# A change to a kernel

A Trainium2 kernel in raw Bass for eight cores. Each change is traced through the code before it is run; then its result is given, and at the end why.

## The inputs

From the reference program:

~~~python
kernel_name = 'mk_cond_resid_d2_seqx_r2_c8b920'
_drawn_inputs = setup_inputs
def setup_inputs(seed: int=0):
    np.random.seed(seed)
    _w = jnp.asarray
    def _rec_inputs():
        import jax
        import jax.numpy as jnp
        _rk = jax.random.key(seed)
        x = 7.22e-05 + 1 * jax.random.normal(jax.random.fold_in(_rk, 1), (8, 512, 1024), jnp.float32)
        _lenS = 512 - jax.random.randint(jax.random.fold_in(_rk, 7), (8,), 0, max(1, 512 // 4) + 1, jnp.int32)
        _lenS2 = 512 - jax.random.randint(jax.random.fold_in(_rk, 8), (8,), 0, max(1, 512 // 4) + 1, jnp.int32)
        cond_2048 = jax.random.bernoulli(jax.random.fold_in(_rk, 11), 0.5063, (8, 1024)).astype(jnp.float32)
        return (x, cond_2048)
    x, cond_2048 = _rec_inputs()
    def _L0_cond_setup():
        import jax, jax.numpy as jnp
        import numpy as np
        NH = 8
        NEG = -1e+30
        key = jax.random.key(seed)
        k1, k2, k3, k4 = jax.random.split(key, 4)
        B, D, T = (4, 512, 1024)
        x = jax.random.normal(k1, (B, D, T), dtype=jnp.float32)
        mask = jax.random.randint(k2, (B, T), 0, 2).astype(jnp.float32)
        lim = float(np.sqrt(6.0 / (D + D)))
        Wq = jax.random.uniform(k3, (D, D), dtype=jnp.float32, minval=-lim, maxval=lim)
        Wo = jax.random.uniform(k4, (D, D), dtype=jnp.float32, minval=-lim, maxval=lim)
        return {'x': x, 'mask': mask, 'Wq': Wq, 'Wo': Wo}
    _L0_cond_all = _L0_cond_setup()
    _L0_cond_in = {k: v for k, v in _L0_cond_all.items() if k in ('Wq', 'Wo')}
    del _L0_cond_all
    def _L1_cond_setup():
        import jax, jax.numpy as jnp
        import numpy as np
        key = jax.random.key(seed)
        k1, k2 = jax.random.split(key)
        B, T, C, K = (4, 2048, 1024, 4)
        x = jax.random.normal(k1, (B, T, C), dtype=jnp.float32)
        w = jax.random.normal(k2, (K, 1, C), dtype=jnp.float32) * 0.1
        return {'x': x, 'w': w}
    _L1_cond_all = _L1_cond_setup()
    _L1_cond_in = {k: v for k, v in _L1_cond_all.items() if k in ()}
    del _L1_cond_all
    return {'x': x, 'cond_2048': cond_2048, 'L0_cond_Wq': _L0_cond_in['Wq'], 'L0_cond_Wo': _L0_cond_in['Wo']}
def setup_inputs(seed=0):
    import zlib
    import numpy as np
    out = dict(_drawn_inputs(seed))
    spreads = {}
    factors = {}
    for name, (base, spread) in spreads.items():
        noise = np.random.default_rng([zlib.crc32(name.encode()), seed]).standard_normal(out[name].shape)
        drawn = base * np.exp(spread * noise) if base else spread * noise
        out[name] = jnp.asarray(drawn.astype(out[name].dtype))
    for name, factor in factors.items():
        out[name] = (out[name] * factor).astype(out[name].dtype)
    return out
~~~

## The kernel

This version passes the check below. Parts that the changes do not touch are left out, as marked.

~~~python
from contextlib import ExitStack
import concourse.bass as bass
from concourse import mybir
F32, F32R, F16, I32 = mybir.dt.float32, mybir.dt.float32r, mybir.dt.float16, mybir.dt.int32
ALU, ACT, AX = mybir.AluOpType, mybir.ActivationFunctionType, mybir.AxisListType
CORES, D, T, HEADS, TAPS = 8, 512, 1024, 8, 8
P = 128
DK = D // HEADS
DC = D // P
PAIRS = HEADS // 2
TT = T // P
SCALE = DK ** -0.5
NEG = -1e30
PAD = TAPS - 1
ROW = PAD + D + TAPS
BANK = 512
SHORT = 576
NT = 5
UNITS = NT * PAIRS
WIDE, HALF = NT * P, SHORT // 2
VALUE_TILES = (0, 1, 2), (3, 4)
X_PAIR, O_BANK, N_BANK, FIFTH = 4, 6, 7, BANK - P
KINDS = "T", "Q", "V", "S", "PA", "PV", "X", "R", "O", "W", "C", "F", "MEAN", "MB"
BIG = 3e38
# ... lines 25 to 38 stand in the diff
MADE_BY = 5 * (0,) + (2, 3, 4, 5, 6, 7, 8, 9, 10, 11, 12) + 4 * (12,)
STORES = 0, 7, 5, 6, 1, 2, 3, 4
GROUPS = (0, 1), (1, 3), (3, 5), (5, TT)
FOUND_BANKS = 3, 1, 3, 1
WARM = 2, 2, 3, 2
# ... lines 44 to 50 left out
S0, S1, X0, X1, O, N = SLOTS = range(6)
class Memory:
    pass
class Plan:
# ... lines 55 to 57 left out
        self.nq = max(b - a for a, b in blocks)
# ... lines 59 to 61 left out
        self.use, self.count, self.turn = {}, [0] * len(SLOTS), 0
        for i in range(nt):
            self._add(("T", i), (S0, S1, X0, X1)[i % 4])
        for key in self.opening():
# ... lines 66 to 69 left out
        self.beside = self._beside()
# ... lines 71 to 93 left out
    def _add(self, key, slot=None):
        if key[0] in ("DEN", "RB", "MB"):
# ... lines 96 to 106 left out
    def pieces(self, u):
        heads = [(0, 1)] if u < 2 else [(0,), (1,)]
# ... lines 109 to 113 left out
    def opening(self):
        maxima, following = ([("M", u, piece) for piece in self.pieces(u)] for u in range(2))
# ... lines 116 to 121 left out
    def _beside(self):
        nt, units = self.nt, range(len(self.units))
        beside = {(u, i, late): [] for u in units for i in range(nt) for late in range(2)}
# ... lines 125 to 142 left out
        before = [(at - 1, nt - 1, 1)] if at > 0 else []
# ... lines 144 to 174 left out
def wait(eng, sem, value):
    if value > 0:
        eng.wait_ge(sem, value)
# ... lines 178 to 210 left out
def setup_pool(nc, pool, m):
# ... lines 212 to 222 left out
    nc.gpsimd.memset(m.xg[:, :, 0:PAD], 0.0).then_inc(m.shapes_ready, 1)
# ... lines 224 to 226 left out
def setup_sync(nc, sp, m):
    sp.dma_start(m.mask[:], m.maskT).then_inc(m.mask_in, 16)
    sp.dma_start(m.wq_t[:], m.wqT.rearrange("(c p) n -> p c n", p=P)).then_inc(m.wq_in, 16)
    sp.wait_ge(m.rows_in[SHORT // P], 16)
# ... lines 231 to 240 left out
        last = nc.tensor.matmul(m.mean_sums[:, c:c + 1], m.mean_row[:, c * P:(c + 1) * P], m.ones[:, 0:1],
                                start=True, stop=True)
# ... lines 243 to 258 left out
        last = nc.tensor.matmul(pos[:, j + 1:TT + 1], m.ones_h[:], m.mask_wide[:, j:j + 1].to_broadcast([P, TT - j]),
                                start=False, stop=True, skip_group_check=True)
# ... lines 261 to 267 left out
def setup_scalar(nc, act, m):
    act.wait_ge(m.shapes_ready, 2)
    nc.scalar.activation(m.ident_r[:], m.ident[:], ACT.Copy).then_inc(m.ident_ready, 1)
    act.wait_ge(m.wq_in, 16)
    nc.scalar.activation(m.wq_hi[:], m.wq_t[:], ACT.Copy).then_inc(m.wq_high, 1)
def setup_vector(nc, dve, m, r):
    pos = m.banks[7]
    def ranges():
# ... lines 276 to 280 left out
        nc.vector.tensor_scalar(m.tail[:], m.token_f[:], m.at_least_one[:], NEG, ALU.is_ge,
                                ALU.mult).then_inc(m.ranges_ready, 1)
    nc.vector.memset(m.mask_wide[:, TT:TT + 1], 0.0)
    nc.vector.memset(f32(r.q_parts[:, :, :, SHORT:WIDE]), 0.0).then_inc(m.blanked, 1)
# ... lines 285 to 295 left out
    nc.vector.scalar_tensor_tensor(m.from_end[:], m.mask[:], -1.0, m.from_end[:], ALU.add,
                                   ALU.mult).then_inc(m.mirrored, 1)
# ... lines 298 to 306 left out
    take_indices(nc, dve, m, 0, m.banks[FOUND_BANKS[0]]).then_inc(m.indices, 1)
    for group in range(1, len(GROUPS) - 1):
        choose(nc, dve, m, group)
        take_indices(nc, dve, m, group, m.banks[FOUND_BANKS[group]]).then_inc(m.indices, 1)
def sum_rows(nc, pool, m, tiles):
    for j in tiles:
# ... lines 313 to 315 left out
        if j:
            total = m.xg[:, 0, PAD:PAD + D] if j == 1 else m.mean_row[:]
            nc.gpsimd.tensor_tensor(m.mean_row[:], total, m.xg[:, j, PAD:PAD + D], ALU.add).then_inc(m.rows_summed, 1)
# ... lines 319 to 321 left out
        last = nc.gpsimd.tensor_tensor(m.wo_lo[:, c, :], m.wo_t[:, c, :], f32(m.wo_hi[:, c, :]), ALU.subtract)
# ... lines 323 to 328 left out
def path_memory(nc, plan):
    r = Memory()
    nq = plan.nq
    with ExitStack() as ctx:
        def sb(name, shape, dt=F32):
            return ctx.enter_context(nc.sbuf_tensor(f"{name}_general", shape, dt))
# ... lines 335 to 338 left out
        r.prob = sb("prob", [P, plan.n_p, 2, nq])
# ... lines 340 to 345 left out
def tensor_program(nc, pe, m, r, plan):
    nt, half = plan.nt, plan.half
    last_unit = len(plan.units) - 1
    def claim(key):
        wait(pe, m.free[plan.slot(key)], plan.before(key))
        return m.psum[plan.slot(key)]
# ... lines 352 to 377 left out
    def projected(p):
        for a in range(2):
            pe.wait_ge(m.free[plan.slot(("Q", p, a))], plan.after(("Q", p, a)))
# ... lines 381 to 388 left out
    def maxima(u, piece):
        p, (i, a, heads) = plan.units[u][1], piece
        s = claim(("M", u, piece))
        pe.wait_ge(m.q_high, 2 * (p + 1))
        for hh in heads:
            rows = slice(hh * DK, (hh + 1) * DK)
            high = r.q_parts[rows, p, 1, :]
            last = nc.tensor.matmul(s[:, hh, 0:half] if len(heads) > 1 else first_bank(s)[:, 0:half],
                                    high[:, i * P:(i + 1) * P], high[:, a * half:(a + 1) * half], start=True, stop=True)
        filled(last, ("M", u, piece))
# ... lines 399 to 407 left out
    def scores(u, i):
# ... lines 409 to 416 left out
        for n in range(4):
            for hh in range(2):
                rows = slice(hh * DK, (hh + 1) * DK)
# ... lines 420 to 425 left out
    def context(u, i):
        qb, p = plan.units[u]
        nq = plan.blocks[qb][1] - plan.blocks[qb][0]
        if i == 0:
            claim(("O", u))
            pe.wait_ge(m.mean_taken, 1)
            if qb == 0:
                for a in range(2):
                    pe.wait_ge(m.free[plan.slot(("V", p, a))], plan.after(("V", p, a)))
        pe.wait_ge(m.free[plan.slot(("S", u, i))], plan.after(("S", u, i)))
        for hh in range(2):
# ... lines 437 to 449 left out
    def spread(u):
        nq = plan.width(u)
# ... lines 452 to 454 left out
        for i in range(n):
            cols = min(P, nq - i * P)
# ... lines 457 to 461 left out
    def output_rows(j, pairs):
        if pairs[0] == 0:
            claim(("W", j))
        w = bank(("W", j))
        for c in pairs:
            for n, (ct, wo) in enumerate(((r.xt_hi, m.wo_hi), (r.xt_lo, m.wo_hi), (r.xt_hi, m.wo_lo))):
                last = nc.tensor.matmul(w, ct[:, c, j * P:(j + 1) * P], wo[:, c, :],
                                        start=c == 0 and n == 0, stop=c == PAIRS - 1 and n == 2)
        if pairs[-1] == PAIRS - 1:
            filled(last, ("W", j))
# ... lines 472 to 481 left out
    def work(key):
# ... lines 483 to 498 left out
        elif key[0] == "W":
            if key[1] == 0:
                pe.wait_ge(m.ctx_low, PAIRS)
# ... lines 502 to 511 left out
    for key in plan.opening():
# ... lines 513 to 527 left out
    pe.wait_ge(m.ctx_low, last_unit)
# ... lines 529 to 534 left out
    pe.wait_ge(m.ctx_low, last_unit + 1)
    for n, j in enumerate(late):
        output_rows(j, range(PAIRS - 1 if n < 3 else 0, PAIRS))
def scalar_program(nc, act, m, r, plan):
# ... lines 539 to 544 left out
    def high_of_rows(i):
        s = first_bank(ready(("T", i)))
        nc.scalar.activation(r.xt_hi[:, :, i * P:(i + 1) * P], s.rearrange("p (c n) -> p c n", c=DC),
                             ACT.Copy).then_inc(m.t_high, 1)
    def high_of_projection(p, a):
        s = ready(("Q", p, a))
        nc.scalar.activation(r.q_parts[:, p, 1, a * half:(a + 1) * half], s[:, 0:half],
                             ACT.Copy).then_inc(m.q_high, 1)
    def copy_values(p, a):
        s = ready(("V", p, a))
        tiles = plan.value_tiles(a)
        drained(nc.scalar.activation(r.v[:, p, tiles[0] * P:(tiles[-1] + 1) * P], s[:, 0:len(tiles) * P], ACT.Copy),
                ("V", p, a))
    def shift(u, hh):
        s = ready(("SH", u, hh))
        row, n = hh * DK, len(plan.tiles(u)) * P
        if u > 1:
            act.wait_ge(m.full[plan.slot(("S", u - 2, nt - 1))], plan.after(("S", u - 2, nt - 1)))
        drained(nc.scalar.activation(r.shift[row:row + 1, u % 2, 0:n], s[row:row + 1, 0:n], ACT.Copy),
                ("SH", u, hh))
    def probabilities(u, i):
        qb = plan.units[u][0]
        nq = plan.blocks[qb][1] - plan.blocks[qb][0]
        s = ready(("S", u, i))
        step = u * nt + i
        if step >= plan.n_p:
            act.wait_ge(m.contexts, step - plan.n_p + 1)
            act.wait_ge(m.summed, plan.summed(*divmod(step - plan.n_p, nt)))
        drained(nc.scalar.activation(r.prob[:, step % plan.n_p, :, 0:nq], s[:, :, 0:nq], ACT.Exp,
                                     bias=m.tail[:, i:i + 1], scale=SCALE), ("S", u, i))
    def raw_context(u):
        qb = plan.units[u][0]
        nq = plan.blocks[qb][1] - plan.blocks[qb][0]
        act.wait_ge(m.contexts, plan.contexts(u, nt - 1))
        wait(act, m.ctx_low, u - 1)
        nc.scalar.activation(r.raw[:, u % 2, 0:nq], m.psum[O][:, 0:nq], ACT.Copy).then_inc(m.free[O], 1)
    def high_of_context(u):
        qb, p = plan.units[u]
        q0, q1 = plan.blocks[qb]
        act.wait_ge(m.free[N], plan.after(("RB", u)))
        nc.scalar.activation(r.xt_hi[:, p, q0:q1], r.raw[:, u % 2, 0:q1 - q0], ACT.Copy).then_inc(m.ctx_high, 1)
    def mean_values():
        act.wait_ge(m.mean_summed, 1)
        nc.scalar.activation(m.xbar[:], m.mean_sums, ACT.Copy, scale=1.0 / T).then_inc(m.channel_mean, 1)
        act.wait_ge(m.mean_projected, 1)
        nc.scalar.activation(m.mean_hi[:], m.mean_column, ACT.Copy).then_inc(m.mean_high, 1)
    def mean_row():
        s = ready(("MB",))
        drained(nc.scalar.activation(m.mean_row[:], s, ACT.Copy), ("MB",))
    def extra(i):
        if i == 0:
            act.wait_ge(m.wq_low, DC)
            act.wait_ge(m.wo_low, 1)
            act.wait_ge(m.full[N], plan.after(("MB",)))
            act.wait_ge(m.free[N], plan.after(("MB",)))
# ... lines 600 to 621 left out
    nc.scalar.activation(m.wo_hi[:], m.wo_t[:], ACT.Copy).then_inc(m.wo_high, 1)
    for key in plan.opening():
# ... lines 624 to 637 left out
def vector_program(nc, dve, m, r, plan):
# ... lines 639 to 645 left out
    def low_of_rows(i):
        s = first_bank(ready(("T", i)))
        dve.wait_ge(m.t_high, i + 1)
        cols = slice(i * P, (i + 1) * P)
        drained(nc.vector.tensor_tensor(r.xt_lo[:, :, cols], s.rearrange("p (c n) -> p c n", c=DC),
                                        f32(r.xt_hi[:, :, cols]), ALU.subtract), ("T", i))
    def low_of_projection(p, a):
# ... lines 653 to 655 left out
        drained(nc.vector.tensor_tensor(low, s[:, 0:half], f32(high), ALU.subtract), ("Q", p, a))
# ... lines 657 to 659 left out
    def maxima(u, piece):
        i, a, heads = piece
        first = plan.tiles(u)[0]
        s = ready(("M", u, piece))
        s = s[:, :, 0:half] if len(heads) > 1 else first_bank(s)[:, 0:half].rearrange("p (o n) -> p o n", o=1)
        drained(nc.vector.tensor_reduce(r.neg_max[:, u % 2, a, heads[0]:heads[-1] + 1, i - first], s, AX.X,
                                        ALU.max, negate=True), ("M", u, piece))
        if piece == plan.pieces(u)[-1]:
            n = len(plan.tiles(u))
            for done in plan.pieces(u)[-2:]:
                dve.wait_ge(m.free[plan.slot(("M", u, done))], plan.after(("M", u, done)))
            if u > 1:
                for hh in range(2):
                    last = ("SH", u - 2, hh)
                    dve.wait_ge(m.full[plan.slot(last)], plan.after(last))
            nc.vector.tensor_tensor(r.neg_row[:, u % 2, 0:2 * n].rearrange("p (h i) -> p h i", h=2),
                                    r.neg_max[:, u % 2, 0, :, 0:n], r.neg_max[:, u % 2, 1, :, 0:n],
                                    ALU.min).then_inc(m.maxima_taken, 1)
# ... lines 678 to 683 left out
    def normalise(u):
        nq = plan.width(u)
        s = ready(("RB", u))
        dve.wait_ge(m.free[O], plan.after(("O", u)))
        raw = r.raw[:, u % 2, 0:nq]
        drained(nc.vector.tensor_tensor(raw, raw, s[:, 0:nq], ALU.mult), ("RB", u))
    def low_of_context(u):
        qb, p = plan.units[u]
        q0, q1 = plan.blocks[qb]
        dve.wait_ge(m.ctx_high, u + 1)
        nc.vector.tensor_tensor(r.xt_lo[:, p, q0:q1], r.raw[:, u % 2, 0:q1 - q0], f32(r.xt_hi[:, p, q0:q1]),
                                ALU.subtract).then_inc(m.ctx_low, 1)
    def add_attended(j):
        x, w = m.xg[:, j, PAD:PAD + D], first_bank(ready(("W", j)))
        dve.wait_ge(m.extra_added, j + 1)
        drained(nc.vector.scalar_tensor_tensor(x, w, m.valid[:, j:j + 1], x, ALU.mult, ALU.add), ("W", j))
    def conv_step(j, what):
        n = plan.conv_index[j, what]
        x, y = m.xg[:, j, PAD:PAD + D], m.y[:, j, :]
        wait(dve, m.conv, n)
        if what == "add":
            add_attended(j)
        elif what == 0:
            dve.wait_ge(m.free[plan.slot(("W", j))], plan.after(("W", j)))
# ... lines 708 to 710 left out
        else:
            tap = what - 1
            ins = nc.vector.scalar_tensor_tensor(y, m.xg[:, j, tap:tap + D],
# ... lines 714 to 739 left out
    take_indices(nc, dve, m, len(GROUPS) - 1, m.banks[FOUND_BANKS[-1]]).then_inc(m.indices, 1)
# ... lines 741 to 746 left out
    nc.vector.tensor_scalar(m.last_tap[:], m.xg[:, :, ROW - 1], 1.0, None, ALU.add).then_inc(m.taps_ready, 1)
    dve.wait_ge(m.taps_ready, 1)
    for key in plan.opening():
# ... lines 750 to 761 left out
def gpsimd_program(nc, pool, m, r, plan):
# ... lines 763 to 770 left out
    def add_extra(i):
        pool.wait_ge(m.extra_made, i + 1)
        to = m.xg[:, i, PAD:PAD + D]
        nc.gpsimd.tensor_tensor(to, to, m.y[:, plan.buffer(i), :], ALU.add).then_inc(m.extra_added, 1)
# ... lines 775 to 778 left out
    pool.wait_ge(m.free[N], plan.after(("MB",)))
# ... lines 780 to 783 left out
    for u, (qb, _) in enumerate(plan.units):
        nq = plan.blocks[qb][1] - plan.blocks[qb][0]
        total = r.prob_sum[:, u % plan.n_s, :, 0:nq]
        for i in range(1, nt):
            step = u * nt + i
            if i == 1:
                pool.wait_ge(m.free[plan.slot(("S", u, 0))], plan.after(("S", u, 0)))
# ... lines 791 to 796 left out
            pool.wait_ge(m.free[plan.slot(("S", u, i))], plan.after(("S", u, i)))
            nc.gpsimd.tensor_tensor(total, first, r.prob[:, step % plan.n_p, :, 0:nq], ALU.add).then_inc(m.summed, 1)
# ... lines 799 to 803 left out
    pool.wait_ge(m.stored, 16 * TT)
def unit(n):
    return divmod(n, PAIRS)
def joint(n):
# ... lines 808 to 828 stand in the diff
            for p, n in enumerate(units):
                beside[n] = beside.get(n, []) + [(("W", t, p), (N_BANK,) if p == 0 else None)]
        self.units = []
# ... lines 832 to 842 stand in the diff
            for key, regions in row:
# ... lines 844 to 856 stand in the diff
    def _add(self, key, regions):
        key = key[:2] if key[0] in ("W", "C") else key
        if regions is None:
            return
        self.index[key] = self.counts.get(key[0], 0)
        self.counts[key[0]] = self.index[key] + 1
        self.banks[key] = regions
# ... lines 864 to 870 stand in the diff
        def sb(name, shape, dt=F32):
            return ctx.enter_context(nc.sbuf_tensor(f"{name}_short", shape, dt))
        r.xt_hi, r.xt_lo = sb("xt_hi", [P, DC, WIDE], F32R), sb("xt_lo", [P, DC, WIDE], F32R)
        r.q_parts = sb("q_parts", [P, PAIRS, 2, WIDE], F32R)
        r.v = sb("v", [P, PAIRS, WIDE])
        r.prob = sb("prob", [P, 2, 2, SHORT])
        r.turned, r.fifth = sb("turned", [P, 2, (NT - 1) * P]), sb("fifth", [P, 2, 2, P])
        r.ctx_hi, r.ctx_lo = sb("ctx_hi", [P, 2, PAIRS, P], F32R), sb("ctx_lo", [P, 2, PAIRS, P], F32R)
# ... lines 879 to 885 stand in the diff
        r.attended_mean = sb("attended_mean", [P, DC])
        r.tap_diag = [sb("tap_diag", [P, TAPS, P], F32R)]
    return r
def late_memory(nc, m, r):
    with ExitStack() as ctx:
        def sb(name, shape, dt=F32):
            return ctx.enter_context(nc.sbuf_tensor(f"{name}_late", shape, dt))
        r.rows_hi = [sb(f"rows_hi{n}", [P, PAD + D], F32R) for n in range(len(TENSOR_TILES))]
        r.rows_lo = [sb(f"rows_lo{n}", [P, PAD + D], F32R) for n in range(len(TENSOR_TILES))]
        r.tap_diag += [sb(f"tap_diag{n}", [P, TAPS, P], F32R) for n in range(1, len(TENSOR_TILES))]
def short_tensor(nc, pe, m, r, order):
    def claim(key):
        for k in order.prior[key]:
            pe.wait_ge(m.taken[k[0]], order.done(k))
        return m.banks[order.banks[key][0]]
    def taken(key):
        pe.wait_ge(m.taken[key[0]], order.done(key))
    def made(ins, key):
        ins.then_inc(m.made[key[0]], 1)
    def turn(out, rows):
        return nc.tensor.matmul(out, rows, m.ident[:], start=True, stop=True, is_transpose=True)
# ... lines 907 to 913 left out
    def project(p, a):
        q = claim(("Q", p, a))
        cols = slice(a * HALF, (a + 1) * HALF)
        if p == 0:
            pe.wait_ge(m.t_high, 3 if a == 0 else NT)
# ... lines 919 to 929 left out
    def values(p, a):
        v = claim(("V", p, a))
        taken(("Q", p, 1))
        pe.wait_ge(m.ident_ready, 1)
        pe.wait_ge(m.blanked, 1)
        for n, i in enumerate(VALUE_TILES[a]):
            for part in (1, 0):
                last = nc.tensor.matmul(v[:, n * P:(n + 1) * P], r.q_parts[:, p, part, i * P:(i + 1) * P],
                                        m.ident_r[:], start=part == 1, stop=part == 0)
# ... lines 939 to 950 stand in the diff
                keys = slice(a * HALF, (a + 1) * HALF)
                flags = {"start": term == 0, "stop": term == 2}
                if joint(n):
                    last = nc.tensor.matmul(s[:, a, 0:HALF], r.last_queries[:, p, own, :],
                                            r.q_parts[:, p, other, keys], **flags)
                else:
                    for hh in range(2):
                        rows = slice(hh * DK, (hh + 1) * DK)
                        last = nc.tensor.matmul(m.pairs[hh][:, a, 0:HALF], r.q_parts[rows, p, own, t * P:(t + 1) * P],
                                                r.q_parts[rows, p, other, keys], **flags)
        made(last, ("S", n))
    def turn_probabilities(key):
        kind, n = key
        s = claim(key)
        hh = 1 if kind == "PV" else 0
        pe.wait_ge(m.exps, exps_to(n) if joint(n) or hh else exps_to(n) - 1)
        for i in range(NT - 1):
# ... lines 968 to 978 stand in the diff
        if joint(n):
            last = turn(s[:, P:2 * P], r.recip[:, n % 2, 0:1].to_broadcast([P, P]))
        else:
            for hh in range(2):
                last = nc.tensor.matmul(s[hh * DK:(hh + 1) * DK, P:2 * P],
                                        r.recip[:, n % 2, hh:hh + 1].to_broadcast([P, DK]), m.ident[:],
                                        start=True, stop=True)
        made(last, ("R", n))
    def context(n):
        t, p = unit(n)
        s = claim(("O", n))
        if t == 0:
            taken(("V", p, 1))
        taken(("PA", n))
        if not joint(n):
            taken(("PV", n))
        pe.wait_ge(m.fifth_taken, n + 1)
# ... lines 996 to 1001 stand in the diff
                    probs, out = turned[rows, 0, heads], s[heads, 0:DK]
                else:
                    probs, out = turned[rows, hh, :], s[heads, 0:P]
                last = nc.tensor.matmul(out, r.v[rows, p, i * P + hh * DK:i * P + (hh + 1) * DK], probs,
                                        start=i == 0, stop=i == NT - 1)
        made(last, ("O", n))
    def output_rows(j, pairs):
        if pairs[0] == 0:
            claim(("W", j))
        w = m.banks[order.banks["W", j][0]]
        for p in pairs:
            pe.wait_ge(m.ctx_low, j * PAIRS + p + 1)
            pe.wait_ge(m.wo_high, p + 1)
            pe.wait_ge(m.wo_low, p + 1)
            for n, (ct, wo) in enumerate(((r.ctx_hi, m.wo_hi), (r.ctx_lo, m.wo_hi), (r.ctx_hi, m.wo_lo))):
                last = nc.tensor.matmul(w, ct[:, j % 2, p, :], wo[:, p, :],
                                        start=p == 0 and n == 0, stop=p == PAIRS - 1 and n == 2)
        if pairs[-1] == PAIRS - 1:
            made(last, ("W", j))
    def convolve_part(j, part):
        turn = TENSOR_TILES.index(j)
        if part:
            pe.wait_ge(m.rows_low, turn + 1)
            rows = r.rows_lo[turn]
        else:
            claim(("C", j))
            pe.wait_ge(m.taps_spread, (turn + 1) * TAPS)
            pe.wait_ge(m.rows_high, turn + 1)
            rows = r.rows_hi[turn]
        first = from_column(j)
        y = m.banks[order.banks["C", j][0]][:, first:D]
        for tap in range(TAPS):
# ... lines 1034 to 1050 left out
    def work(key):
        if key[0] == "T":
            transpose_rows(key[1])
        elif key[0] == "Q":
            project(*key[1:])
        elif key[0] == "V":
            values(*key[1:])
        elif key[0] == "S":
# ... lines 1059 to 1064 stand in the diff
            context(key[1])
        elif key[0] == "MEAN":
            mean_values()
        elif key[0] == "MB":
            mean_row()
        elif key[0] == "W":
            output_rows(key[1], [key[2]])
        elif key[0] == "C":
            convolve_part(*key[1:])
        elif key[0] == "F":
            search(nc, pe, m, len(GROUPS) - 1, claim(key))
    idle_products(nc, m, WARM[-1])
    for key in order.opening:
        work(key)
    for n in range(UNITS):
# ... lines 1080 to 1092 stand in the diff
    next_product = [0]
    def made(key):
        act.wait_ge(m.made[key[0]], order.done(key))
        return m.banks[order.banks[key][0]]
    def taken(ins, key):
        ins.then_inc(m.taken[key[0]], 1)
    def high_of_rows(i):
        s = made(("T", i))
        nc.scalar.activation(r.xt_hi[:, :, i * P:(i + 1) * P], s.rearrange("p (c n) -> p c n", c=DC),
                             ACT.Copy).then_inc(m.t_high, 1)
    def high_of_projection(p, a):
        s = made(("Q", p, a))
        nc.scalar.activation(r.q_parts[:, p, 1, a * HALF:(a + 1) * HALF], s[:, 0:HALF],
                             ACT.Copy).then_inc(m.q_high, 1)
    def copy_values(p, a):
        s, tiles = made(("V", p, a)), VALUE_TILES[a]
        taken(nc.scalar.activation(r.v[:, p, tiles[0] * P:(tiles[-1] + 1) * P], s[:, 0:len(tiles) * P], ACT.Copy),
              ("V", p, a))
    def probabilities(n):
        for hh in range(1 if joint(n) else 2):
            act.wait_ge(m.maxima_taken, exps_to(n) if joint(n) else exps_to(n) - 1 + hh)
            s = m.pairs[order.pair(n) + hh]
# ... lines 1115 to 1136 stand in the diff
            nc.scalar.activation(m.x_by_channel[:, c, :], m.x_by_channel[:, c, :], ACT.Copy, scale=1.0 / T,
                                 accum_out=r.xbar[:, c:c + 1]).then_inc(m.channel_mean, 1)
    def high_of_wo(c):
        act.wait_ge(m.wo_in, 16)
        nc.scalar.activation(m.wo_hi[:, c, :], m.wo_t[:, c, :], ACT.Copy).then_inc(m.wo_high, 1)
    def mean_row():
        s = made(("MB",))
        taken(nc.scalar.activation(m.mean_row[:], s, ACT.Copy), ("MB",))
    def spread_tap(turn, tap):
        j = TENSOR_TILES[turn]
        act.wait_ge(m.taps_ready, 1)
# ... lines 1148 to 1150 left out
    def high_of_attended(j):
        act.wait_ge(m.taken["W"], order.done(("W", j)))
        cols = slice(from_column(j), PAD + D)
        nc.scalar.activation(r.rows_hi[TENSOR_TILES.index(j)][:, cols], m.xg[:, j, cols],
                             ACT.Copy).then_inc(m.rows_high, 1)
    def product(n):
        j, tap = MADE[n]
        if n == 0:
            act.wait_ge(m.taps_ready, 1)
            act.wait_ge(m.taken["MB"], 1)
        if n >= PRODUCTS:
            act.wait_ge(m.extra_added, EXTRAS.index(MADE[n - PRODUCTS]) + 1)
        rows, factor = ((m.mean_row[:], m.invalid[:, j:j + 1]) if tap is None else
                        (m.xg[:, j, tap:tap + D], m.xg[:, j, PAD + D + tap:PAD + D + tap + 1]))
        nc.scalar.activation(r.product[:, n % PRODUCTS, :], rows, ACT.Copy, scale=factor).then_inc(m.extra_made, 1)
    def last_product(j):
        act.wait_ge(m.extra_added, EXTRAS.index((j, None)) + 1)
# ... lines 1168 to 1175 left out
    def copy_convolved(j):
        s = made(("C", j))
        cols = slice(from_column(j), D)
        taken(nc.scalar.activation(m.y[:, j, cols], s[:, cols], ACT.Copy), ("C", j))
    def work(key):
        if key[0] == "Q":
            high_of_projection(*key[1:])
        elif key[0] == "V":
            copy_values(*key[1:])
        elif key[0] == "MB":
# ... lines 1186 to 1201 stand in the diff
            for c in range(2):
                high_of_wo(2 * WO_AT.index(n) + c)
        products_to(MADE_BY[n])
        for turn, at in enumerate(SPREAD_AT):
            if at <= n < at + 3:
                for tap in range(3 * (n - at), min(3 * (n - at) + 3, TAPS)):
                    spread_tap(turn, tap)
        for j, at in ATTENDED_AT.items():
            if n == at:
# ... lines 1211 to 1219 stand in the diff
    copy_convolved(NT - 1)
def short_vector(nc, dve, m, r, order):
    next_step = [0]
    def made(key):
        dve.wait_ge(m.made[key[0]], order.done(key))
        return m.banks[order.banks[key][0]]
    def taken(ins, key):
        ins.then_inc(m.taken[key[0]], 1)
    def low_of_rows(i):
        s = made(("T", i))
        dve.wait_ge(m.t_high, i + 1)
        cols = slice(i * P, (i + 1) * P)
        taken(nc.vector.tensor_tensor(r.xt_lo[:, :, cols], s.rearrange("p (c n) -> p c n", c=DC),
                                      f32(r.xt_hi[:, :, cols]), ALU.subtract), ("T", i))
    def low_of_projection(p, a):
        s = made(("Q", p, a))
        dve.wait_ge(m.q_high, order.done(("Q", p, a)))
        low, high = (r.q_parts[:, p, n, a * HALF:(a + 1) * HALF] for n in range(2))
        taken(nc.vector.tensor_tensor(low, s[:, 0:HALF], f32(high), ALU.subtract), ("Q", p, a))
    def last_queries(p):
        dve.wait_ge(m.taken["Q"], order.done(("Q", p, 1)))
        dve.wait_ge(m.blanked, 2)
        for hh in range(2):
            rows = slice(hh * DK, (hh + 1) * DK)
            nc.vector.tensor_copy(r.last_queries[rows, p, :, hh * DK:(hh + 1) * DK],
                                  f32(r.q_parts[rows, p, :, (NT - 1) * P:SHORT])).then_inc(m.last_ready, 1)
# ... lines 1246 to 1254 left out
    def maxima(n, hh):
        dve.wait_ge(m.made["S"], n + 1)
        s = m.pairs[order.pair(n) + hh][:, :, 0:HALF]
        nc.vector.tensor_tensor_reduce(s, s, r.mask_row[:].rearrange("p (a k) -> p a k", a=2), -SCALE, BIG, ALU.add,
                                       ALU.min, r.neg_max[:, n % 2, hh:hh + 1]).then_inc(m.maxima_taken, 1)
    def invert(n):
        heads = slice(0, 1 if joint(n) else 2)
        dve.wait_ge(m.exps, exps_to(n))
        nc.vector.reciprocal(r.recip[:, n % 2, heads], r.sums[:, n % 2, heads]).then_inc(m.inverted, 1)
    def copy_spread(n):
# ... lines 1265 to 1283 stand in the diff
        dve.wait_ge(m.extra_added, EXTRAS.index((j, None)) + 1)
        taken(nc.vector.scalar_tensor_tensor(x, w, m.valid[:, j:j + 1], x, ALU.mult, ALU.add), ("W", j))
    def low_of_attended(j):
        turn = TENSOR_TILES.index(j)
        dve.wait_ge(m.taken["W"], order.done(("W", j)))
        dve.wait_ge(m.rows_high, turn + 1)
        cols = slice(from_column(j), PAD + D)
        nc.vector.tensor_tensor(r.rows_lo[turn][:, cols], m.xg[:, j, cols], f32(r.rows_hi[turn][:, cols]),
                                ALU.subtract).then_inc(m.rows_low, 1)
    def conv_step(j, tap):
        cols = from_column(j) or D
        x, y = m.xg[:, j, PAD:PAD + cols], m.y[:, j, 0:cols]
        if tap == PAD:
            if j < NT:
                dve.wait_ge(m.taken["W"], order.done(("W", j)))
            else:
                dve.wait_ge(m.extra_added, EXTRAS.index((j, None)) + 1)
            dve.wait_ge(m.taken["MB"], 1)
            dve.wait_ge(m.wo_low, DC)
            ins = nc.vector.tensor_scalar(y, x, m.last_tap[:, j:j + 1], None, ALU.mult)
        else:
            dve.wait_ge(m.conv, CONV_STEPS.index((j, tap - 1 if tap else PAD)) + 1)
            ins = nc.vector.scalar_tensor_tensor(y, m.xg[:, j, tap:tap + cols],
# ... lines 1307 to 1313 left out
    def work(key):
        if key[0] == "Q":
            low_of_projection(*key[1:])
        elif key[0] == "F":
            taken(take_indices(nc, dve, m, len(GROUPS) - 1, m.banks[order.banks[key][0]]), key)
    low_of_wq(nc, dve, m)
    nc.vector.tensor_scalar(r.mask_row[:], m.order_h[:, 0:SHORT], m.rank[:, TT:TT + 1], NEG, ALU.is_ge,
                            ALU.mult).then_inc(m.chain, 1)
    for i in range(NT):
        low_of_rows(i)
    for key in order.opening:
# ... lines 1325 to 1335 stand in the diff
            if n == at + 1:
                low_of_attended(j)
        conv_to(CONV_BY[n][0])
        for key in order.units[n]:
# ... lines 1340 to 1346 left out
        if PAIRS <= n < 2 * PAIRS:
            last_queries(n - PAIRS)
        if n == TAPS_AT:
            for j in range(TT):
                dve.wait_ge(m.rows_in[j], 16)
            dve.wait_ge(m.shapes_ready, 3)
            nc.vector.tensor_scalar(m.last_tap[:], m.xg[:, :, ROW - 1], 1.0, None,
# ... lines 1354 to 1365 stand in the diff
    conv_to(CONV_TAIL[1])
    normalise(UNITS - 1)
    low_of_context(UNITS - 1)
    add_attended(NT - 1)
    low_of_attended(NT - 1)
    conv_to(len(CONV_STEPS))
def short_gpsimd(nc, pool, m, r, order):
# ... lines 1373 to 1375 left out
    def store(j):
        if j in TENSOR_TILES:
            pool.wait_ge(m.taken["C"], order.done(("C", j)))
            if from_column(j):
                pool.wait_ge(m.conv, CONV_STEPS.index((j, PAD - 1)) + 1)
        elif j in POOL_TILES:
            pool.wait_ge(m.extra_added, EXTRAS.index((j, PAD - 1)) + 1)
        else:
            pool.wait_ge(m.conv, CONV_STEPS.index((j, PAD - 1)) + 1)
        scatter(j)
    def low_of_wo_chunk(c):
        pool.wait_ge(m.wo_high, c + 1)
        nc.gpsimd.tensor_tensor(m.wo_lo[:, c, :], m.wo_t[:, c, :], f32(m.wo_hi[:, c, :]),
                                ALU.subtract).then_inc(m.wo_low, 1)
    def extra(n):
# ... lines 1391 to 1396 stand in the diff
        if tap:
            pool.wait_ge(m.extra_added, n)
        if (j, tap) in MADE:
            made = MADE.index((j, tap))
            pool.wait_ge(m.extra_made, made + 1)
            more = r.product[:, made % PRODUCTS, :]
        else:
            more = m.mean_row[:]
        to = x if tap is None else y
        ins = nc.gpsimd.tensor_tensor(to, to, more, ALU.add)
        ins.then_inc(m.extra_added, 1)
    pool.wait_ge(m.taken["F"], 1)
# ... lines 1409 to 1416 left out
def cond_attn_conv(nc, x_rows, x, maskT, wqT, woT, wo, out):
    with ExitStack() as ctx:
        def sb(name, shape, dt=F32):
            return ctx.enter_context(nc.sbuf_tensor(name, shape, dt))
# ... lines 1421 to 1431 left out
        m.xg = sb("xg", [P, TT, ROW])
# ... lines 1433 to 1442 left out
        m.x_by_channel, m.wo_by_row = sb("x_by_channel", [P, DC, T]), sb("wo_by_row", [P, DC, D])
# ... lines 1444 to 1447 left out
        m.pairs = [s[:] for s in two]
        m.banks = [s[:, a, :] for s in two for a in range(2)] + [s[:, :] for s in one]
# ... lines 1450 to 1461 left out
        m.ctx_high, m.ctx_low, m.maxima_taken = sem("ctx_high"), sem("ctx_low"), sem("maxima_taken")
        m.contexts, m.summed, m.conv = sem("contexts"), sem("summed"), sem("conv")
        m.stored, m.zeroed, m.taps_ready = sem("stored"), sem("zeroed"), sem("taps_ready")
        m.mean_projected, m.mean_taken = sem("mean_projected"), sem("mean_taken")
        m.mean_high = sem("mean_high")
        m.extra_made, m.extra_added, m.last_products = sem("extra_made"), sem("extra_added"), sem("last_products")
        m.normalised = sem("normalised")
        m.taps_spread, m.rows_high, m.blanked = sem("taps_spread"), sem("rows_high"), sem("blanked")
        m.made = {kind: sem(f"made_{kind}") for kind in KINDS}
# ... lines 1471 to 1477 stand in the diff
        m.full, m.free = sems("full", len(SLOTS)), sems("free", len(SLOTS))
        with ExitStack() as early:
            def early_sb(name, shape, dt=F32):
                return early.enter_context(nc.sbuf_tensor(name, shape, dt))
            m.choice = early_sb("choice", [P, TT, T], F16)
            m.order_i, m.order_h = early_sb("order_i", [P, T], I32), early_sb("order_h", [P, T], F16)
            m.before = early_sb("before", [P, P], F16)
# ... lines 1485 to 1530 left out
~~~

## The check

Each version is built for the chip and then run in the instruction-level simulator with its race detector on. The run must end, and the outputs must be finite and agree with the reference within bounds. A version can fail by a data race, a semaphore race, a deadlock, NaN or inf, wrong values, a read of memory that it has not written, or a refusal by the build. The simulator fills memory that was never written with NaN and refuses most reads of bytes that still belong to an earlier tile.

## Change 1, to the kernel above

~~~diff
--- before.py
+++ after.py
@@ -25,14 +25,15 @@
 CHAIN = 3
 TENSOR_TILES, POOL_TILES = (0, 2, 4), (7,)
 MEANS_AT, WO_AT, TAPS_AT, ATTENDED_AT = (0, 1), (3, 4), 5, {0: 7, 2: 15}
-OUTPUT_AT = (5, 5, 6, 6), (10, 10, 11, 11), (13, 13, 14, 14), (17, 17, 17, 17)
+OUTPUT_AT = (5, 5, 6, 6), (10, 10, 11, 11), (13, 13, 14, 14), (17, 17, 17, 17), (19,)
 ADD_AT = 7, 12, 15, 18
 TAP_ORDER = (PAD,) + tuple(range(PAD))
 CONV_STEPS = [(j, tap) for tap in TAP_ORDER for j in (5, 6)] + [(j, tap) for j in (1, 3, 4) for tap in TAP_ORDER]
-CONV_BY = 6 * ((0, 0),) + ((1, 2), (2, 4), (5, 6), (7, 9), (11, 12), (14, 16), (16, 17), (18, 19), (20, 21), (21, 22),
-                           (22, 23), (24, 24), (26, 27), (28, 30))
-CONV_TAIL = 31, 32
-EXTRAS = [(j, None) for j in (0, 5, 6, 1, 7, 2)] + [(7, tap) for tap in range(PAD)] + [(3, None), (4, None)]
+CONV_BY = 6 * ((0, 0),) + ((0, 2), (2, 4), (5, 6), (7, 9), (11, 12), (14, 16), (16, 17), (18, 19), (20, 21), (21, 22),
+                           (22, 23), (24, 24), (24, 26), (26, 29))
+CONV_TAIL = 30, 32
+FIRST_COLUMN = 160
+EXTRAS = [(j, None) for j in (5, 0, 6, 1, 7, 2)] + [(7, tap) for tap in range(PAD)] + [(3, None), (4, None)]
 SPREAD_AT = 5, 10, 14
 MADE = [(j, tap) for j, tap in EXTRAS if j < NT or tap is not None]
 PRODUCTS = 3
@@ -808,21 +809,25 @@
     return n >= (NT - 1) * PAIRS
 def exps_to(n):
     return 2 * (n + 1) if not joint(n) else 2 * (NT - 1) * PAIRS + n + 1 - (NT - 1) * PAIRS
+def scores_in(n):
+    return 2 * (n % 2), 2 * (n % 2) + 1
+def joint_scores(n):
+    return [k for k in ((n, n + 1) if n == (NT - 1) * PAIRS else (n + 1,)) if k < UNITS]
 def from_column(j):
-    return D // 2 if j == NT - 1 else 0
+    return FIRST_COLUMN if j == NT - 1 else 0
 class Order:
     def __init__(self):
         self.index, self.banks, self.prior = {}, {}, {}
         self.counts, self.holder = {}, {}
         self.opening = [(("T", 0), (0,)), (("T", 1), (2,)), (("T", 2), (4,)), (("T", 3), (5,)), (("T", 4), (O_BANK,)),
-                        (("Q", 0, 0), (N_BANK,)), (("Q", 0, 1), (4,)), (("Q", 1, 0), (5,))]
-        beside = {0: [(("Q", 1, 1), (O_BANK,)), (("V", 0, 0), (N_BANK,)), (("V", 0, 1), (4,))],
+                        (("Q", 0, 0), (N_BANK,)), (("Q", 0, 1), (4,))]
+        beside = {0: [(("Q", 1, 0), (5,)), (("Q", 1, 1), (O_BANK,)), (("V", 0, 0), (N_BANK,)), (("V", 0, 1), (4,))],
                   1: [(("Q", 2, 0), (N_BANK,)), (("Q", 2, 1), (O_BANK,)), (("V", 1, 0), (N_BANK,)),
                       (("V", 1, 1), (4,))],
                   2: [(("Q", 3, 0), (N_BANK,)), (("Q", 3, 1), (4,)), (("V", 2, 0), (N_BANK,)), (("V", 2, 1), (5,)),
                       (("MEAN",), (N_BANK,))],
                   3: [(("V", 3, 0), (4,)), (("V", 3, 1), (5,)), (("F",), (4,))],
-                  4: [(("MB",), (N_BANK,))],
+                  5: [(("MB",), (X_PAIR + 1,))],
                   8: [(("C", 0, 0), (N_BANK,))], 9: [(("C", 0, 1), None)],
                   16: [(("C", 2, 0), (N_BANK,)), (("C", 2, 1), None)]}
         for t, units in enumerate(OUTPUT_AT):
@@ -832,11 +837,18 @@
         for key, regions in self.opening:
             self._add(key, regions)
         for n in range(UNITS):
-            row = [(("S", n), (0, 1, 2, 3) if not joint(n) else (2 * (n % 2), 2 * (n % 2) + 1))]
+            row = []
+            if joint(n):
+                row += self._probabilities(n - 1) if joint(n - 1) else []
+                row += [(("S", k), scores_in(k)) for k in joint_scores(n)[:1]]
+            else:
+                row += [(("S", n), (0, 1, 2, 3))]
             if n > 1:
                 row += [(("O", n - 2), (O_BANK,))]
-            if n:
+            if n and not joint(n - 1):
                 row += self._probabilities(n - 1)
+            if joint(n):
+                row += [(("S", k), scores_in(k)) for k in joint_scores(n)[1:]]
             row += beside.get(n, [])
             if n:
                 row += [(("R", n - 1), (O_BANK,))]
@@ -844,13 +856,13 @@
                 self._add(key, regions)
             self.units.append([key for key, _ in row])
         n = UNITS - 1
-        for key, regions in [(("O", n - 1), (O_BANK,)), (("PA", n), (X_PAIR,)), (("R", n), (1,)),
-                             (("W", NT - 1), (N_BANK,)), (("O", n), (3,)), (("C", NT - 1), (0,))]:
+        for key, regions in self._probabilities(n) + [
+                (("O", n - 1), (O_BANK,)), (("R", n), (1,)), (("O", n), (3,)), (("C", NT - 1), (0,))]:
             self._add(key, regions)
         self.opening = [key for key, _ in self.opening]
     def _probabilities(self, n):
         if joint(n):
-            return [(("PA", n), (X_PAIR,))]
+            return [(("PA", n), (X_PAIR,)), (("X", n), (X_PAIR + 1,))]
         return [(("PA", n), (X_PAIR,)), (("PV", n), (X_PAIR + 1,))]
     def pair(self, n):
         return n % 2 if joint(n) else 0
@@ -864,7 +876,9 @@
         self.prior[key] = sorted({self.holder[n] for n in regions if n in self.holder})
         self.holder.update({n: key for n in regions})
     def done(self, key):
-        return exps_to(key[1]) if key[0] == "S" else self.index[key] + 1
+        if key[0] in ("S", "X"):
+            return exps_to(key[1]) if key[0] == "S" else key[1] + 1
+        return self.index[key] + 1
 def short_memory(nc, m):
     r = Memory()
     with ExitStack() as ctx:
@@ -879,7 +893,8 @@
         r.last_queries = sb("last_queries", [P, PAIRS, 2, P], F32R)
         r.mask_row = sb("mask_row", [P, SHORT])
         r.neg_max, r.sums, r.recip = sb("neg_max", [P, 2, 2]), sb("sums", [P, 2, 2]), sb("recip", [P, 2, 2])
-        r.spread = sb("spread", [P, P])
+        r.turned_last = m.x_by_channel[:, 2:4, 0:(NT - 1) * P]
+        r.spread, r.context = sb("spread", [P, P]), sb("context", [P, 2, P])
         r.product = m.x_by_channel[:, 0:2, :].rearrange("p c t -> p (c t)")[:, 0:PRODUCTS * D].rearrange(
             "p (n d) -> p n d", d=D)
         r.xbar = sb("xbar", [P, DC])
@@ -939,12 +954,14 @@
         made(last, ("V", p, a))
     def scores(n):
         t, p = unit(n)
-        if n:
+        if n and not joint(n - 1):
             turn_fifth(n - 1)
         taken(("Q", p, 1))
         claim(("S", n))
         if joint(n):
             pe.wait_ge(m.last_ready, 2 * (p + 1))
+            if joint(n - 2):
+                pe.wait_ge(m.fifth_taken, (NT - 1) * PAIRS)
         s = m.pairs[order.pair(n)]
         for term, (own, other) in enumerate(((1, 1), (1, 0), (0, 1))):
             for a in range(2):
@@ -968,11 +985,14 @@
             last = turn(s[:, i * P:(i + 1) * P], r.prob[:, n % 2, hh, i * P:(i + 1) * P])
         made(last, key)
     def turn_fifth(n):
-        wait(pe, m.fifth_taken, n if not joint(n + 1) else n - 1)
-        for hh in range(1 if joint(n) else 2):
-            pe.wait_ge(m.exps, exps_to(n) if joint(n) else exps_to(n) - 1 + hh)
-            last = turn(m.pairs[order.pair(n + 1)][0:DK, hh, FIFTH:BANK], r.prob[:, n % 2, hh, (NT - 1) * P:SHORT])
-        return last
+        if joint(n):
+            s = claim(("X", n))[0:DK, 0:P]
+            turn(s, r.prob[:, n % 2, 0, (NT - 1) * P:SHORT]).then_inc(m.made["X"], 1)
+            return
+        wait(pe, m.fifth_taken, n)
+        for hh in range(2):
+            pe.wait_ge(m.exps, exps_to(n) - 1 + hh)
+            turn(m.pairs[0][0:DK, hh, FIFTH:BANK], r.prob[:, n % 2, hh, (NT - 1) * P:SHORT])
     def spread(n):
         s = claim(("R", n))
         pe.wait_ge(m.inverted, n + 1)
@@ -996,6 +1016,8 @@
         for i in range(NT):
             rows = slice(0, P if i < NT - 1 else DK)
             turned = r.turned[:, :, i * P:(i + 1) * P] if i < NT - 1 else r.fifth[:, n % 2, :, :]
+            if joint(n) and i < NT - 1:
+                turned = r.turned_last[:, n % 2:, i * P:(i + 1) * P]
             for hh in range(2):
                 heads = slice(hh * DK, (hh + 1) * DK)
                 if joint(n):
@@ -1059,6 +1081,8 @@
             scores(key[1])
         elif key[0] in ("PA", "PV"):
             turn_probabilities(key)
+        elif key[0] == "X":
+            turn_fifth(key[1])
         elif key[0] == "R":
             spread(key[1])
         elif key[0] == "O":
@@ -1080,13 +1104,13 @@
         for key in order.units[n]:
             work(key)
     last = UNITS - 1
+    turn_probabilities(("PA", last))
+    turn_fifth(last)
     context(last - 1)
-    turn_fifth(last).then_inc(m.made["X"], 1)
-    turn_probabilities(("PA", last))
     spread(last)
-    output_rows(NT - 1, [0, 1, 2])
+    output_rows(NT - 1, [1])
     context(last)
-    output_rows(NT - 1, [3])
+    output_rows(NT - 1, [2, 3])
     convolve_part(NT - 1, 0)
     convolve_part(NT - 1, 1)
 def short_scalar(nc, act, m, r, order):
@@ -1115,22 +1139,27 @@
             nc.scalar.activation(r.prob[:, n % 2, hh, :].rearrange("p (a k) -> p a k", a=2), s[:, :, 0:HALF], ACT.Exp,
                                  bias=r.neg_max[:, n % 2, hh:hh + 1], scale=-1.0,
                                  accum_out=r.sums[:, n % 2, hh:hh + 1]).then_inc(m.exps, 1)
-            if n and hh == 0:
+            if n and hh == 0 and not joint(n - 1):
                 copy_fifth(n - 1)
     def copy_turned(key):
-        taken(nc.scalar.activation(r.turned[:, 1 if key[0] == "PV" else 0, :], made(key), ACT.Copy), key)
+        kind, n = key
+        to = r.turned_last[:, n % 2, :] if joint(n) else r.turned[:, 1 if kind == "PV" else 0, :]
+        taken(nc.scalar.activation(to, made(key), ACT.Copy), key)
     def copy_fifth(n):
-        heads = slice(0, 1 if joint(n) else 2)
-        nc.scalar.activation(r.fifth[0:DK, n % 2, heads, :], m.pairs[order.pair(n + 1)][0:DK, heads, FIFTH:BANK],
-                             ACT.Copy).then_inc(m.fifth_taken, 1)
+        if joint(n):
+            act.wait_ge(m.made["X"], n + 1 - (NT - 1) * PAIRS)
+            turned, to = m.banks[X_PAIR + 1][0:DK, 0:P], r.fifth[0:DK, n % 2, 0, :]
+        else:
+            turned, to = m.pairs[0][0:DK, :, FIFTH:BANK], r.fifth[0:DK, n % 2, :, :]
+        nc.scalar.activation(to, turned, ACT.Copy).then_inc(m.fifth_taken, 1)
     def high_of_context(n):
         t, p = unit(n)
         nq = DK if joint(n) else P
         if t > 1 and p == 0:
             act.wait_ge(m.made["W"], order.done(("W", t - 2)))
         act.wait_ge(m.normalised, n + 1)
-        o = m.banks[order.banks["O", n][0]]
-        nc.scalar.activation(r.ctx_hi[:, t % 2, p, 0:nq], o[:, 0:nq], ACT.Copy).then_inc(m.ctx_high, 1)
+        nc.scalar.activation(r.ctx_hi[:, t % 2, p, 0:nq], r.context[:, n % 2, 0:nq],
+                             ACT.Copy).then_inc(m.ctx_high, 1)
     def channel_means(half):
         act.wait_ge(m.x_in[half], 16)
         for c in (2 * half, 2 * half + 1):
@@ -1186,16 +1215,23 @@
             mean_row()
         elif key[0] in ("PA", "PV"):
             copy_turned(key)
+        elif key[0] == "X":
+            copy_fifth(key[1])
+        elif key[0] == "S" and joint(key[1]):
+            probabilities(key[1])
     for i in range(NT):
         high_of_rows(i)
     for key in order.opening:
         work(key)
     for n in range(UNITS):
-        probabilities(n)
-        if n > 1:
-            high_of_context(n - 2)
+        if not joint(n):
+            probabilities(n)
+            if n > 1:
+                high_of_context(n - 2)
         for key in order.units[n]:
             work(key)
+            if joint(n) and key == ("O", n - 2):
+                high_of_context(n - 2)
         if n in MEANS_AT:
             channel_means(MEANS_AT.index(n))
         if n in WO_AT:
@@ -1211,9 +1247,8 @@
                 high_of_attended(j)
             if n == at + (2 if j == 0 else 1):
                 copy_convolved(j)
-    act.wait_ge(m.made["X"], 1)
+    copy_turned(("PA", UNITS - 1))
     copy_fifth(UNITS - 1)
-    copy_turned(("PA", UNITS - 1))
     high_of_context(UNITS - 2)
     high_of_context(UNITS - 1)
     high_of_attended(NT - 1)
@@ -1265,19 +1300,19 @@
         taken(nc.vector.tensor_copy(r.spread[:], made(("R", n))[:, P:2 * P]), ("R", n))
     def normalise(n):
         dve.wait_ge(m.taken["R"], order.done(("R", n)))
-        o = made(("O", n))
+        o, to = made(("O", n)), r.context[:, n % 2, :]
         if joint(n):
             for hh in range(2):
                 rows, cols = (slice(hh * DK, (hh + 1) * DK),) * 2
-                last = nc.vector.tensor_tensor(o[rows, 0:DK], o[rows, 0:DK], r.spread[rows, cols], ALU.mult)
+                last = nc.vector.tensor_tensor(to[rows, 0:DK], o[rows, 0:DK], r.spread[rows, cols], ALU.mult)
         else:
-            last = nc.vector.tensor_tensor(o[:, 0:P], o[:, 0:P], r.spread[:], ALU.mult)
+            last = nc.vector.tensor_tensor(to, o[:, 0:P], r.spread[:], ALU.mult)
         last.then_inc(m.normalised, 1)
     def low_of_context(n):
         t, p = unit(n)
         nq = DK if joint(n) else P
         dve.wait_ge(m.ctx_high, n + 1)
-        nc.vector.tensor_tensor(r.ctx_lo[:, t % 2, p, 0:nq], m.banks[order.banks["O", n][0]][:, 0:nq],
+        nc.vector.tensor_tensor(r.ctx_lo[:, t % 2, p, 0:nq], r.context[:, n % 2, 0:nq],
                                 f32(r.ctx_hi[:, t % 2, p, 0:nq]), ALU.subtract).then_inc(m.ctx_low, 1)
     def add_attended(j):
         x, w = m.xg[:, j, PAD:PAD + D], made(("W", j))
@@ -1325,11 +1360,14 @@
         work(key)
     dve.wait_ge(m.chain, CHAIN + 1)
     for n in range(UNITS):
-        maxima(n, 0)
-        if not joint(n):
-            maxima(n, 1)
+        scored = joint_scores(n) if joint(n) else [n]
+        for k in scored[:1]:
+            for hh in range(1 if joint(k) else 2):
+                maxima(k, hh)
         if n > 1:
             normalise(n - 2)
+        for k in scored[1:]:
+            maxima(k, 0)
         if n in ADD_AT:
             add_attended(ADD_AT.index(n))
         for j, at in ATTENDED_AT.items():
@@ -1354,12 +1392,10 @@
                                     ALU.add).then_inc(m.taps_ready, 1)
             dve.wait_ge(m.taps_ready, 1)
         conv_to(CONV_BY[n][1])
-        if n < UNITS - 1:
-            invert(n)
+        invert(n)
         if n:
             copy_spread(n - 1)
     normalise(UNITS - 2)
-    invert(UNITS - 1)
     conv_to(CONV_TAIL[0])
     low_of_context(UNITS - 2)
     copy_spread(UNITS - 1)
@@ -1391,6 +1427,7 @@
         j, tap = EXTRAS[n]
         x, y = m.xg[:, j, PAD:PAD + D], m.y[:, j, :]
         if n == 0:
+            pool.wait_ge(m.taps_ready, 1)
             pool.wait_ge(m.taken["MB"], 1)
         if tap == 0:
             pool.wait_ge(m.last_products, POOL_TILES.index(j) + 1)
@@ -1471,7 +1508,7 @@
         m.taken = {kind: sem(f"taken_{kind}") for kind in KINDS if kind not in ("S", "O")}
         m.exps, m.inverted, m.last_ready = sem("exps"), sem("inverted"), sem("last_ready")
         m.fifth_taken = sem("fifth_taken")
-        m.taken["S"], m.taken["O"] = m.exps, m.ctx_low
+        m.taken["S"], m.taken["O"], m.taken["X"] = m.exps, m.normalised, m.fifth_taken
         m.rows_low, m.wo_rows_in = sem("rows_low"), sem("wo_rows_in")
         m.x_in = sems("x_in", 2)
         m.rows_in = sems("rows_in", TT)
~~~

### Trace

1. Hunks in order.
- Constants: a fifth row of OUTPUT_AT, new CONV_BY and CONV_TAIL, FIRST_COLUMN = 160, first two EXTRAS swapped.
- Order: Q(1,0) moves to unit 0. MB moves to unit 5, bank 5. Joint rows use `scores_in` and `joint_scores`, with a new key X in bank 5.
- `done` treats X as n+1.
- Memory: `turned_last` over x_by_channel[:, 2:4], new `context` [P, 2, P].
- Tensor: `turn_fifth` for joint units claims X; a fifth_taken wait before S18 and S19; new tail order.
- Scalar: copy_fifth and copy_turned targets, high_of_context source, S keys drive joint exps.
- Vector: normalise writes `context`; maxima run ahead; invert is unconditional.
- Pool: a taps_ready wait at extra 0. Semaphores: taken["O"] = normalised, taken["X"] = fifth_taken.

2. Joint rows by hand. exps_to(15..19) = 32, 33, 34, 35, 36.
- Unit 16: S16 (0,1), O14, PA15, PV15, S17 (2,3), C2, R15.
- Unit 17: PA16 (4), X16 (5), S18 (0,1), O15, W3, R16.
- Unit 18: PA17, X17, S19 (2,3), O16, R17.
- Unit 19: PA18, X18, no S, O17, W(4,0), R18.
- Tail: PA19, X19, O18, R19 (bank 1), O19 (3), C4 (0).
The code's tail calls follow this order, with W(4) pairs 1, 2, 3 between, so the claims match the code.

3. Can exp(n) overwrite r.prob[:, n % 2] before the turns of n-2 have read it? The exp waits on maxima_taken, and maxima wait `m.made["S"], n + 1`. S17 follows PA15 and PV15, and turn_fifth(15) sits in scores(16). S18 follows PA16 and X16; S19 follows PA17 and X17. The Trainium skill's TensorE page says MATMULs start and complete in program order, so S complete implies those turns complete. Closed.

4. The fifth block of unit 15 lies in banks 0 and 1, beside S16. copy_fifth(15) runs after exp(16). S18 rewrites those banks; its claim asks exps >= 33 only, which does not cover the copy. The new `pe.wait_ge(m.fifth_taken, (NT - 1) * PAIRS)` asks 16, which is copies 0 to 15. That line closes it.

5. X counts. X16 claims PV15: taken PV 16. X17 claims X16: fifth_taken >= 17, and copy_fifth(16) is the 17th. X19 needs 19. Scalar waits made["X"] for 1, 2, 3, 4. The transpose takes [128, 64] to [64, 128] in bank 5. It has no exps wait, but PA n precedes it and waits exps_to(n). r.fifth[n % 2]: X16 follows O14, X17 follows O15, X18 follows O16, X19 follows O17, so the old reader has finished.

6. Is turned_last written before its reader and not over one? PA16 is now before O15, yet O15 reads r.turned, and copy_turned(16) writes turned_last[0]. PA18 rewrites slot 0 after O16; PA19 rewrites slot 1 after O17. Context reads `r.turned_last[:, n % 2:, ...]` then index 0, which is slot n % 2. x_by_channel planes 2 and 3 were last printed in channel_means, at n = 1; product uses only planes 0 and 1.

7. r.context: normalise(n) writes slot n % 2 in iteration n+2. Its old readers are high_of_context(n-2) and low_of_context(n-2). The low one waits ctx_high >= n-1, so scalar has read. The loop's low_of_context call is in omitted lines; its tail calls for 18 and 19 imply n-2 per iteration. Joint units write both row halves, columns 0:64, and the readers take 0:64. The normalised increment comes with the second instruction, on a FIFO engine.

8. Freeing O at normalised: high and low no longer read PSUM, so R n claiming O n-1 with normalised >= n is enough. O16 claims R16, taken by copy_spread(16) in iteration 17. No two engines meet in bank 6.

9. Statistics: exp(17) writes sums[1], read by invert(15) in iteration 15, before maxima(17) in iteration 16. neg_max[0] rewritten by maxima(18) after S18's claim of exps 33; maxima(19) after 34. recip[1] is rewritten by invert(17) after copy_spread(15) waited R15; invert(19) follows copy_spread(17). Fine.

10. Deadlock? Iteration 16 on vector: maxima(16), normalise(14), maxima(17). PE reaches S17 after O14, needing R14 taken in iteration 15, and PA15/PV15, needing exps 32. Scalar: exp(16), high(14) after normalise(14), copies of PA15 and PV15, exp(17). Iteration 17: maxima(18), normalise(15), then W3 needs ctx_low 16, whose high(15) follows exp(18). invert(19) needs exps 36: exp(19) is in scalar unit 18, maxima(19) in vector iteration 18. PE unit 19: W(4,0) needs ctx_low 17 and W3 taken at iteration 18. Tail: W(4,1) needs 18, then O19, then pairs 2 and 3 need 19 and 20. R19 needs inverted 20, already raised. No cycle.

11. MB in bank 5: claims PV4, taken by scalar before its own MB copy; PV5 then claims MB. W0 claims MEAN in bank 7. Formerly MB's claim on bank 7 also waited MEAN. Does mean_row now lack that order? PE lines for mean_row are left out, as is the vector use of MEAN. If vector takes MEAN by iteration 3, PE's scores(5) waits exps of unit 4, after maxima(4), which covers it. Nothing printed shows a gap.

12. Extras: extra 0 is now (5, None), which does not wait extra_made, the former path to taps_ready. The added `pool.wait_ge(m.taps_ready, 1)` restores the row-load order, since vector waits all rows_in first. Step (6, PAD) needs extra_added 3: extra 1 needs product 0, made by scalar at n = 5. CONV_BY has 20 entries; at n = 6 the pre-step goal is 0, so nothing stalls early.

13. Convolution of tile 4: PE and copy take 160:512, vector 0:160, high and low rows 160:519; tap 7 ends at 518. The inner lines are left out but `first` is from from_column. Conv goals: tile 3 starts at step 24 in iteration 18, after add_attended(3). CONV_TAIL 32 ends before tile 4's steps.

14. Q(1,0) after S0: scores(0) needs taken Q 2 only, index order unchanged; S1 needs Q(1,1), issued in unit 0. Space: `context` adds 1 KiB per partition; the total cannot be formed.

15. No fault is found. The riskiest access is S18 over banks 0 and 1 while copy_fifth(15) reads them, closed by the fifth_taken wait of 16. Residual doubt lies in the omitted mean_row order and in space. The forecast is a pass.

Verdict before the run: it passes the check (chance of passing: 82 in 100).

### Result

The version passed the check. It also gave the right result on a Trainium2 chip.

## Why change 1 passed

A near version failed with a data race:

~~~text
RaceCondition: Single-core race (core 0)
READ(xg) without proper synchronization with prior op WRITE(xg) that updates rows_in5 to 16, but this READ only waited on rows_in5 >= 0. The prior op is SDMA packets on SWDGE queue 0 (qPoolDynamic) engines 0,1,2,3,4,5,6,7,8,9,10,11,12,13,14,15 (#5 on engine 0).
Prior Instruction I-5278 :  PL DMACopy out=[dt.float32@xg_set+2642:[[4216, 128], [1, 520]]] in=[dt.float32@x_rows_set:[[520, 1024], [1, 520]], dt.int32@token_at_set+5:[[8, 128], [1, 1]], R[Pool_last_index_5276]] queue=qPoolDynamic mode=Copy oob_is_err=True cce_op=AluOpType.bypass single_packet=False ant_dge_precooked=False  update:S[rows_in5]+=16
[cut]
~~~

From that version to this one:

~~~diff
--- before.py
+++ after.py
@@ -810,4 +810,6 @@
 def exps_to(n):
     return 2 * (n + 1) if not joint(n) else 2 * (NT - 1) * PAIRS + n + 1 - (NT - 1) * PAIRS
+def scores_in(n):
+    return 2 * (n % 2), 2 * (n % 2) + 1
 def joint_scores(n):
     return [k for k in ((n, n + 1) if n == (NT - 1) * PAIRS else (n + 1,)) if k < UNITS]
@@ -839,5 +841,5 @@
             if joint(n):
                 row += self._probabilities(n - 1) if joint(n - 1) else []
-                row += [(("S", k), (2 * (k % 2), 2 * (k % 2) + 1)) for k in joint_scores(n)]
+                row += [(("S", k), scores_in(k)) for k in joint_scores(n)[:1]]
             else:
                 row += [(("S", n), (0, 1, 2, 3))]
@@ -846,4 +848,6 @@
             if n and not joint(n - 1):
                 row += self._probabilities(n - 1)
+            if joint(n):
+                row += [(("S", k), scores_in(k)) for k in joint_scores(n)[1:]]
             row += beside.get(n, [])
             if n:
@@ -1357,9 +1361,12 @@
     dve.wait_ge(m.chain, CHAIN + 1)
     for n in range(UNITS):
-        for k in joint_scores(n) if joint(n) else [n]:
+        scored = joint_scores(n) if joint(n) else [n]
+        for k in scored[:1]:
             for hh in range(1 if joint(k) else 2):
                 maxima(k, hh)
         if n > 1:
             normalise(n - 2)
+        for k in scored[1:]:
+            maxima(k, 0)
         if n in ADD_AT:
             add_attended(ADD_AT.index(n))
@@ -1421,4 +1428,5 @@
         x, y = m.xg[:, j, PAD:PAD + D], m.y[:, j, :]
         if n == 0:
+            pool.wait_ge(m.taps_ready, 1)
             pool.wait_ge(m.taken["MB"], 1)
         if tap == 0:
~~~

The change swaps the first two entries of `EXTRAS`, so Pool's extra 0 becomes `(5, None)`, which adds `m.mean_row[:]` straight into row tile 5 of `xg`. Before, extra 0 was `(0, None)`, which is in `MADE`: Pool waited `extra_made`, and scalar's `product(0)` had itself waited `m.taps_ready`. Vector raises `taps_ready` only after `dve.wait_ge(m.rows_in[j], 16)` for every tile. `(5, None)` is not in `MADE`, so that chain is gone for the first extra, and `taken["MB"]` says nothing about the row load of tile 5. The added `pool.wait_ge(m.taps_ready, 1)` puts it back.

The near version lacks that line. Its message names a read of `xg` that waited `rows_in5 >= 0`, against the qPoolDynamic DMA writing at offset 2642; a row is 527 elements, so 2642 = 5 × 527 + 7, the start of tile 5's data. The reading instruction is cut. Of the lines that differ, the Pool wait is the only one that orders anything after the row loads, and the first access that it guards is extra 0's read of tile 5. Pool having issued that DMA orders nothing: the Trainium skill's DMA page says only the full completion increment shows the data landed. The near version also orders S17 and its maxima earlier; the message does not concern those lines.

The joint reordering holds too: `pe.wait_ge(m.fifth_taken, (NT - 1) * PAIRS)` keeps S18 off banks 0 and 1 until `copy_fifth(15)` has read them.

The trace in hindsight. Step 12 decided it: it saw that `(5, None)` skips `extra_made` and that `taps_ready` restores the order. Step 15 nonetheless ranked the fifth-block access as the riskiest.

Step 5's four pairs agree with step 2's order: O15, for example, is in unit 17 and X17 in unit 18.

Step 7 guessed the loop's `low_of_context`; step 11 rested on the omitted `mean_row`; step 14 left space open. The pass settles step 11's order in the simulator and step 14's space.

To carry over. When the order of Pool extras changes, check what the new first extra waits on: if it skips the product path, it also loses the wait on the row loads that came through it.
